# A change to a kernel

A Trainium2 kernel in raw Bass. Each change is traced through the code before it is run; then its result is given, and at the end why.

## The inputs

The reference program's inputs, by name, type and shape:

~~~text
x: float32 [16, 128, 256]
ctx_1024: float32 [16, 128, 128]
fside_BxSx2_0: float32 [16, 128, 2]
L0_xattn_Wq: float32 [256, 256]
L0_xattn_Wkv: float32 [128, 512]
L0_xattn_Wout: float32 [256, 256]
L0_xattn_bout: float32 [256]
L0_ffn_W1: float32 [1024, 256]
L0_ffn_b1: float32 [1024]
L0_ffn_W2: float32 [256, 1024]
L0_ffn_b2: float32 [256]
L0_ffn_s_act1: float32 [1]
L0_ffn_s_act2: float32 [1]
~~~

## The kernel

This version passes the check below. Parts that the changes do not touch are left out, as marked.

~~~python
import numpy as np
import concourse.bass as bass
from concourse import mybir
from contextlib import ExitStack
F32 = mybir.dt.float32
F32R = mybir.dt.float32r
BF16 = mybir.dt.bfloat16
I16 = mybir.dt.int16
I32 = mybir.dt.int32
ALU = mybir.AluOpType
ACT = mybir.ActivationFunctionType
AX = mybir.AxisListType
BATCH, TOK, DIM, CTX, HEADS, FFN = 16, 128, 256, 128, 32, 1024
HD = DIM // HEADS
GROUPS = HEADS // 4
DC = DIM // 128
FC = FFN // 128
EPS = 1e-5
SCALE = 1.0 / float(np.sqrt(np.float32(HD)))
QMIN, QMAX, HMAX = -8.0, 7.0, 15.0
ROPE_FREQ = float(np.float32(10000.0) ** np.float32(-0.5))
TWO_PI_HI = 6.28125
TWO_PI_MID = float(np.float32(2 * np.pi - 6.28125) - np.float32(2 * np.pi - 6.28125) % np.float32(2.0 ** -21))
TWO_PI_LO = float(2 * np.pi - 6.28125 - TWO_PI_MID)
SIN_LIMIT = 3.1415925
S_NORM, S_PROJ, S_STACK, S_MAX, S_ATT, S_OUT, S_FFN = range(7)
STEPS = BATCH + S_FFN
LOOP_FROM, LOOP_TO = S_FFN + 2, BATCH
XT, SQ0, MX1, QK, SQ1, XQ, AT1, H0, H1, VV, MX0, AT2, WO, SK0, SK1, YY = range(16)
PIECES = 16
PIECE_BANK = (0, 1, 2, 0, 1, 2, 0, 2, 1, 2, 1, 0, 0, 2, 1, 2)
EXPO = 4
LAG = 2
LOADS = ((0, 1), (1, 2), (2, 4), (4, 8), (8, 16))
NEG_ROW = 24
VREG = 3
class Step:
    def __init__(self, it, s, looped, held=None):
        self.it, self.s, self.looped = it, s, looped
        self.held = {} if held is None else held
    def value(self, per_turn, at):
        return self.held.get((per_turn, at), per_turn * self.it + at)
    def hold(self, eng, stage, per, k):
        if self.looped:
            key = (2 * per, per * (self.s - stage) + k)
            if key not in self.held:
                reg = eng.alloc_register()
                eng.reg_add(reg, key[0] * self.it, key[1])
                self.held[key] = eng.snap(reg)
    def has(self, stage):
        return self.looped or 0 <= self.s - stage < BATCH
    def ring(self, stage):
        return (self.s - stage) % 2
    def batch(self, stage):
        return self.value(2, self.s - stage) if self.looped else self.s - stage
    def wait(self, eng, sem, stage, per, k):
        at = per * (self.s - stage) + k
        if self.looped:
            assert at > 0
            eng.wait_ge(sem, self.value(2 * per, at))
        elif at > 0:
            eng.wait_ge(sem, at)
    def wait_dma(self, eng, sems, stage, per, back=0):
        sem = sems[self.ring(stage)]
        at = per * ((self.s - stage) // 2 + 1 - back)
        if self.looped:
            assert at > 0
            eng.wait_ge(sem, self.value(per, at))
        elif at > 0:
            eng.wait_ge(sem, at)
def run_steps(eng, body, hold=None):
    for s in range(LOOP_FROM):
        body(Step(0, s, False))
    with eng.Fori(0, (LOOP_TO - LOOP_FROM) // 2) as it:
        held = {}
        turn = [Step(it, LOOP_FROM + u, True, held) for u in range(2)]
        if hold:
            for st in turn:
                hold(st)
        for st in turn:
            body(st)
    for s in range(LOOP_TO, STEPS):
        body(Step(0, s, False))
def bcast(ap, axis, n):
    ap = ap.unsqueeze(axis)
    shape = list(ap.shape)
    shape[axis] = n
    return ap.broadcast_to(shape)
def xattn_ffn_kernel(nc, x, ctx_in, pos, wq_d, wkv_d, wout_d, bout_d, w1_d, b1_d, w2_d, b2_d, s1_d, s2_d, out_d):
    stack = ExitStack()
    with stack:
        def sb(name, shape, dt=F32):
            return stack.enter_context(nc.sbuf_tensor(name, shape, dt))
        def sem(name):
            return stack.enter_context(nc.semaphore(name))
        def sems(name, n=2):
            return [sem(f"{name}{i}") for i in range(n)]
        ident = sb("ident", [128, 128])
# ... lines 99 to 150 left out
        rot = sb("rot", [128, 2, 2 * DIM])
        q_rows = sb("q_rows", [128, 2, HEADS, 32])
        k_rows = sb("k_rows", [128, 2, HEADS, 32])
        q_comp = sb("q_comp", [128, 2, GROUPS, 128], F32R)
        k_stack = sb("k_stack", [128, 2, GROUPS, 128], F32R)
        q_diag = sb("q_diag", [128, 2, GROUPS, 512], F32R)
# ... lines 157 to 179 left out
        def bank(name):
            return stack.enter_context(nc.psum_tensor(name, [128, 512], F32))
        ps_max = [bank("ps_max0"), bank("ps_max1")]
        ps_exp = [bank("ps_exp0"), bank("ps_exp1")]
        ps_av = bank("ps_av")
        ps_misc = [bank(f"ps_misc{n}") for n in range(3)]
        loaded = sems("loaded", len(LOADS))
        c_loaded = sems("c_loaded")
        stored = sem("stored")
        early_loaded = sem("early_loaded")
        late_loaded = sem("late_loaded")
        diag_placed = sems("diag_placed")
        neg_placed = [sems("neg_placed_lo"), sems("neg_placed_hi")]
        id_ready = sem("id_ready")
        rope_step = sem("rope_step")
        ang_ready = sem("ang_ready")
        trig_ready = sem("trig_ready")
        wprep = sem("wprep")
        scales_ready = sem("scales_ready")
        bias_ready = sem("bias_ready")
        b1_cleared = sem("b1_cleared")
# ... lines 201 to 203 left out
        wT_in_psum = sem("wT_in_psum")
        wT_ready = sems("wT_ready")
        pads_ready = sem("pads_ready")
        zeros_ready = sem("zeros_ready")
# ... lines 208 to 218 left out
        hi_ready = sem("hi_ready")
        lo_ready = sem("lo_ready")
# ... lines 221 to 223 left out
        q_in_psum = sem("q_in_psum")
        q_ready = sem("q_ready")
        k_in_psum = sem("k_in_psum")
# ... lines 227 to 231 left out
        exp_scores = sem("exp_scores")
# ... lines 233 to 257 left out
        def copy_wT(eng, n):
            src = ps_exp[n % 2][:, 0:256].bitcast(BF16).rearrange("p (f c) -> p f c", f=4)
            which, c, quarter = n // 4, n // 2 % 2, n % 2
            fs = slice(4 * quarter, 4 * quarter + 4)
            dst = w1T[:, c, fs, :] if which == 0 else w2T[:, fs, 128 * c:128 * c + 128]
            return eng.tensor_copy(dst, src) if eng is nc.vector else eng.copy(dst, src)
        def copy_weights(eng, bank_n):
            for n in range(bank_n, 8, 2):
                eng.wait_ge(wT_in_psum, n + 1)
                copy_wT(eng, n).then_inc(wT_ready[bank_n], 1)
        out_pairs = out_d.rearrange("(k two) t d -> k t two d", two=2)
        def wait_loaded(eng, st, stage):
            if not st.looped:
                b = st.s - stage
                for n, (lo, hi) in enumerate(LOADS):
                    if lo == b or (st.s == LOOP_FROM - 1 and lo > b):
                        eng.wait_ge(loaded[n], 16)
        def all_rows(ap):
            return bcast(ap, 0, 128)
        @block.sync
        def _(sp):
            def load(n):
                lo, hi = LOADS[n]
                sp.dma_start(x_all[:, lo:hi, :], x[lo:hi].rearrange("b t d -> t b d")).then_inc(loaded[n], 16)
            def load_context(st):
                r, b = st.ring(S_NORM), st.batch(S_NORM)
                st.wait(sp, xT_in_psum, S_NORM, 1, -1)
                sp.dma_start(c_in[:, r, :], ctx_in[b]).then_inc(c_loaded[r], 16)
            def place_queries(st):
                r = st.ring(S_STACK)
                st.wait(sp, q_ready, S_STACK, 2, 2)
                st.wait(sp, exp_scores, S_STACK, GROUPS, -GROUPS)
                if not st.looped and st.s < S_STACK + 2:
                    sp.wait_ge(zeros_ready, r + 1)
                for j in range(4):
                    rows, cols = slice(32 * j, 32 * j + 32), slice(128 * j, 128 * j + 128)
                    sp.dma_start(q_diag[rows, r, :, cols].bitcast(F32), q_comp[rows, r, :, :].bitcast(F32))\
                      .then_inc(diag_placed[r], 16)
            def place_maxima(st, half, stage):
                r = st.ring(stage)
                st.wait(sp, mxT_ready, stage, 2, half + 1)
                for j in range(4):
                    row = 32 * j + NEG_ROW
                    dst = q_diag[row:row + 1, r, 4 * half:4 * half + 4, 128 * j:128 * j + 128]
                    sp.dma_start(dst.bitcast(F32), mxT[j:13 + j:4, r, half, :].bitcast(F32))\
                      .then_inc(neg_placed[half][r], 16)
            def store(st):
                st.wait(sp, y_ready, S_FFN, 1, 1)
                pair = st.value(1, (st.s - S_FFN) // 2)
                sp.dma_start(out_pairs[pair], y[:, :, :]).then_inc(stored, 16)
            def body(st):
                if st.has(S_NORM) and st.s > 0:
                    load_context(st)
                if st.has(S_ATT):
                    place_maxima(st, 1, S_ATT)
                if st.has(S_STACK):
                    place_queries(st)
                if st.has(S_MAX):
                    place_maxima(st, 0, S_MAX)
                if st.has(S_FFN) and st.ring(S_FFN) == 1:
                    store(st)
            load(0)
            load_context(Step(0, 0, False))
            for c in range(DC):
                sp.dma_start(wq[:, c, :], wq_d[128 * c:128 * c + 128, :]).then_inc(early_loaded, 16)
            sp.dma_start(wkv[:, :], wkv_d).then_inc(early_loaded, 16)
            load(1)
            sp.dma_start(w1[:, :, :], w1_d.rearrange("(c p) d -> p c d", p=128)).then_inc(late_loaded, 16)
            sp.dma_start(w2[:, :, :], w2_d.rearrange("(c p) f -> p c f", p=128)).then_inc(late_loaded, 16)
            load(2)
            late = [
# ... lines 329 to 331 left out
                (s_act[:, 0:1], all_rows(s1_d)),
                (s_act[:, 1:2], all_rows(s2_d)),
            ]
            sp.wait_ge(b1_cleared, 1)
            late += [(b1[32 * n:32 * n + FC, :], b1_d.rearrange("(c p) -> c p", p=128)) for n in range(3)]
            for dst, src in late:
                sp.dma_start(dst, src, allow_slow_non_contiguous=True).then_inc(late_loaded, 16)
            load(3)
            load(4)
            run_steps(sp, body, lambda st: st.hold(sp, S_STACK, GROUPS, -GROUPS))
            sp.wait_ge(stored, 16 * BATCH // 2)
        LATE = 16 * 10
        EARLY = 16 * 3
        POS = sem("pos_loaded")
        @block.gpsimd
        def _(pool):
            pool.memset(b1[:, :], 0.0).then_inc(b1_cleared, 1)
            pool.memset(ident[:, :], 0.0).then_inc(id_ready, 1)
            pool.wait_ge(id_ready, 1)
# ... lines 351 to 354 left out
            pool.wait_ge(id_ready, 4)
            pool.memset(q_rows[:, :, :, :], 0.0).then_inc(pads_ready, 1)
            pool.memset(k_rows[:, :, :, :], 0.0).then_inc(pads_ready, 1)
            pool.wait_ge(pads_ready, 2)
            pool.memset(k_rows[:, :, :, NEG_ROW:NEG_ROW + 1], -1.0).then_inc(pads_ready, 1)
            def clear_diagonal(r):
                pool.memset(q_diag[:, r, :, :].bitcast(I32), 0).then_inc(zeros_ready, 1)
            def fill_strips():
                pool.memset(v_strip[:, :, :, :], 0.0).then_inc(strips_ready, 1)
                pool.wait_ge(strips_ready, 1)
                for s in range(VREG):
                    for g in range(s, GROUPS, VREG):
                        ins = pool.memset(v_strip[:, :, 4 * g:4 * g + 4, 9 * s + HD:9 * s + HD + 1], 1.0)
                ins.then_inc(strips_ready, 1)
            def norm(st):
                r = st.ring(S_NORM)
                st.wait(pool, var1_ready, S_NORM, 1, 1)
                st.wait(pool, xn_ready, S_NORM, 1, -1)
                pool.tensor_tensor(rstd1[:, r, :], var1[:, r, :], minus_half[:, :], ALU.pow).then_inc(rstd1_ready, 1)
            def rotate(st):
                r = st.ring(S_PROJ)
                st.wait(pool, rope_terms, S_PROJ, 3, 3)
                st.wait(pool, hi_ready, S_PROJ, 2, -2)
                st.wait(pool, lo_ready, S_PROJ, 2, -2)
                pool.tensor_tensor(rot[:, r, :], by_cos[:, r, :], by_sin[:, r, :], ALU.add).then_inc(rot_ready, 1)
            def split_low(st):
                r = st.ring(S_PROJ)
                for n, (rows, at) in enumerate(((q_rows, 16), (k_rows, 8))):
                    st.wait(pool, hi_ready, S_PROJ, 2, n + 1)
                    src = rot[:, r, n * DIM:(n + 1) * DIM].rearrange("p (h d) -> p h d", d=HD)
                    pool.tensor_tensor(rows[:, r, :, at:at + HD], src, rows[:, r, :, 0:HD], ALU.subtract)\
                        .then_inc(lo_ready, 1)
            def place_values(st):
                r = st.ring(S_MAX)
                st.wait(pool, v_copied, S_MAX, 1, 1)
                st.wait(pool, av_done, S_MAX, GROUPS, -GROUPS)
                if not st.looped and st.s == S_MAX:
                    pool.wait_ge(strips_ready, 2)
                for region in range(3):
                    n = min(VREG, GROUPS - VREG * region)
                    h = 4 * VREG * region
                    strips = v_strip[:, r, h:h + 4 * n, :].rearrange("p (s i) c -> p s i c", s=n)
                    for s in range(n):
                        vals = v_comp[:, r, (h + 4 * s) * HD:(h + 4 * s + 4) * HD].rearrange("p (i d) -> p i d", d=HD)
                        nothing = bcast(zeros[:, 0:HD], 1, 4)
                        ins = pool.tensor_tensor(strips[:, s, :, 9 * s:9 * s + HD], vals, nothing, ALU.add)
                ins.then_inc(v_ready, 1)
            def residual_bias(st):
                r = st.ring(S_ATT)
                wait_loaded(pool, st, S_ATT)
                if not st.looped and st.s == S_ATT:
                    pool.wait_ge(late_loaded, LATE)
                st.wait(pool, x2_ready, S_ATT, 1, -1)
                pool.tensor_tensor(x_b[:, r, :], x_all[:, st.batch(S_ATT), :], bout[:, :], ALU.add).then_inc(x_b_ready, 1)
            def norm2(st):
                r = st.ring(S_OUT)
                st.wait(pool, var2_ready, S_OUT, 1, 1)
                st.wait(pool, xq_ready, S_OUT, 1, -1)
                pool.tensor_tensor(rstd2[:, r, :], var2[:, r, :], minus_half[:, :], ALU.pow).then_inc(rstd2_ready, 1)
            def output_bias(st):
                r = st.ring(S_OUT)
                st.wait(pool, x2_ready, S_OUT, 1, 1)
                st.wait(pool, y_ready, S_OUT, 1, -1)
                pool.tensor_tensor(x2_b[:, r, :], x2[:, r, :], b2q[:, :], ALU.add).then_inc(x2_b_ready, 1)
            def body(st):
                if not st.looped and st.s == 1:
                    clear_diagonal(1)
                    fill_strips()
                if not st.looped and st.s == 2:
                    pool.wait_ge(wmax_ready, 2)
                    pool.partition_all_reduce(wmax_all[:, :], wmax[:, :], 128, bass.bass_isa.ReduceOp.max)\
                        .then_inc(wmax_shared, 1)
                if not st.looped and st.s == S_OUT:
                    pool.wait_ge(bias_ready, 2)
                if st.has(S_PROJ):
                    rotate(st)
                    split_low(st)
                if st.has(S_ATT):
                    residual_bias(st)
                if st.has(S_MAX):
                    place_values(st)
                if not st.looped and st.s == 0:
                    clear_diagonal(0)
                if st.has(S_NORM):
                    norm(st)
                if st.has(S_OUT):
                    norm2(st)
                    output_bias(st)
            run_steps(pool, body)
        @block.scalar
        def _(act):
            act.dma_start(pos_sb[:, :, :], pos.rearrange("b t p -> t b p")).then_inc(POS, 16)
            act.wait_ge(id_ready, 2)
            act.copy(ident_bf[:, :], ident[:, :]).then_inc(ident_bf_ready, 1)
            act.wait_ge(ang_ready, 1)
            act.activation(trig[:, :, :], red[:, 3, :, :], ACT.Sin).then_inc(trig_ready, 1)
            def copy_xT(st):
                r = st.ring(S_PROJ)
                st.wait(act, xT_in_psum, S_PROJ, 1, 1)
                st.wait(act, v_in_psum, S_PROJ, 1, -1)
                act.copy(xT[:, r, :], ps_misc[PIECE_BANK[XT]][:, 0:DIM + CTX]).then_inc(xT_ready, 1)
            def split_high(st):
                r = st.ring(S_PROJ)
                st.wait(act, rot_ready, S_PROJ, 1, 1)
                if not st.looped and st.s == S_PROJ:
                    act.wait_ge(pads_ready, 3)
                st.wait(act, q_in_psum, S_PROJ, 2, -2)
                q = bcast(rot[:, r, 0:DIM].rearrange("p (h d) -> p h d", d=HD), 2, 2)
                q_out = q_rows[:, r, :, 0:2 * HD].bitcast(F32R).rearrange("p h (c d) -> p h c d", d=HD)
                act.copy(q_out, q).then_inc(hi_ready, 1)
                st.wait(act, k_in_psum, S_PROJ, 2, -2)
                k = bcast(rot[:, r, DIM:2 * DIM].rearrange("p (h d) -> p h d", d=HD), 2, 2)
                k_out = k_rows[:, r, :, :].bitcast(F32R).rearrange("p h (c d) -> p h c d", d=HD)[:, :, 0:3:2, :]
                act.copy(k_out, k).then_inc(hi_ready, 1)
            def copy_v(st):
                r = st.ring(S_PROJ)
                st.wait(act, v_in_psum, S_PROJ, 1, 1)
                st.wait(act, v_ready, S_PROJ, 1, -1)
                act.copy(v_comp[:, r, :], ps_misc[PIECE_BANK[VV]][:, 0:DIM]).then_inc(v_copied, 1)
            def copy_keys(st, half):
                r = st.ring(S_STACK)
                st.wait(act, k_in_psum, S_STACK, 2, half + 1)
                st.wait(act, exp_scores, S_STACK, GROUPS, 4 * half + 4 - 2 * GROUPS)
                act.copy(k_stack[:, r, 4 * half:4 * half + 4, :],
                         ps_misc[PIECE_BANK[(SK0, SK1)[half]]][:, :].rearrange("p (g t) -> p g t", g=4)).then_inc(k_ready, 1)
            def exponentials(st, g):
                st.wait(act, exp_scores, S_ATT, GROUPS, g + 1)
                st.wait(act, av_done, S_ATT, GROUPS, g + 1 - EXPO)
                act.activation(expo[:, g % EXPO, :], ps_exp[g % 2][:, :], ACT.Exp, scale=SCALE).then_inc(exp_done, 1)
            def copy_av(st):
                r = st.ring(S_OUT)
                st.wait(act, av_done, S_OUT, GROUPS, GROUPS)
                st.wait(act, attn_in_psum, S_OUT, 1, -1)
                act.copy(av[:, r, :], ps_av[:, 0:384]).then_inc(av_copied, 1)
            def copy_attnT(st):
                r = st.ring(S_OUT)
                st.wait(act, attnT_in_psum, S_OUT, 1, 1)
                st.wait(act, wo_in_psum, S_OUT, 1, -1)
                act.copy(attnT[:, r, :], ps_misc[PIECE_BANK[AT2]][:, 0:DIM]).then_inc(attnT_ready, 1)
            def copy_xqT(st):
                r = st.ring(S_FFN)
                st.wait(act, xqT_in_psum, S_FFN, 1, 1)
                st.wait(act, h_in_psum, S_FFN, 2, -2)
                act.copy(xqT[:, r, :], ps_misc[PIECE_BANK[XQ]][:, 0:DIM // 2].bitcast(BF16)).then_inc(xqT_ready, 1)
            def relu(st, half):
                r = st.ring(S_FFN)
                st.wait(act, h_in_psum, S_FFN, 2, half + 1)
                st.wait(act, hq_ready, S_FFN, 2, half - 3)
                if not st.looped and st.s == S_FFN and half == 0:
                    act.wait_ge(scales_ready, 1)
                act.activation(h_i[:, r, 4 * half:4 * half + 4, :].rearrange("p f t -> p (f t)"),
                               ps_misc[PIECE_BANK[(H0, H1)[half]]][:, :], ACT.Relu, scale=relu_scale[:, :])\
                   .then_inc(relu_done, 1)
            def body(st):
                for g in range(GROUPS):
                    if g == LAG and st.has(S_OUT):
                        copy_av(st)
                    if st.has(S_ATT):
                        exponentials(st, g)
                    if g == 0 and st.has(S_PROJ):
                        copy_xT(st)
                    if g == 2 and st.has(S_FFN):
                        copy_xqT(st)
                    if g == 3 and st.has(S_PROJ):
                        split_high(st)
                    if g == 4 and st.has(S_FFN):
                        relu(st, 0)
                    if g == 5 and st.has(S_FFN):
                        relu(st, 1)
                    if g == 5 and st.has(S_PROJ):
                        copy_v(st)
                    if g == 5 and st.has(S_OUT):
                        copy_attnT(st)
                    if g == 6 and st.has(S_STACK):
                        copy_keys(st, 0)
                    if g == 7 and st.has(S_STACK):
                        copy_keys(st, 1)
                if not st.looped and st.s == S_ATT - 1:
                    copy_weights(act, 1)
            run_steps(act, body)
        @block.vector
        def _(dve):
            steps = [0]
            def link(ins, chain):
                steps[0] += 1
                ins.then_inc(chain, 1)
                dve.wait_ge(chain, steps[0])
            def rope_tables():
                dve.wait_ge(POS, 16)
                for f, freq in enumerate((1.0, ROPE_FREQ)):
                    link(dve.tensor_scalar(ang[:, :, :, f], pos_sb[:, :, :], freq, None, ALU.mult), rope_step)
                angles = ang[:, :, :, :].rearrange("p b a f -> p (b a f)")
                for n in range(2):
                    link(dve.tensor_scalar(turns[:, n, :], angles, 1.0 / (2 * np.pi), 0.25 * n, ALU.mult, ALU.add), rope_step)
                    link(dve.tensor_copy(red[:, 0, n, :], turns[:, n, :]), rope_step)
                    link(dve.scalar_tensor_tensor(out=red[:, 1, n, :], in0=red[:, 0, n, :], scalar=-TWO_PI_HI, in1=angles,
                                                  op0=ALU.mult, op1=ALU.add), rope_step)
                    link(dve.scalar_tensor_tensor(out=red[:, 2, n, :], in0=red[:, 0, n, :], scalar=-TWO_PI_MID,
                                                  in1=red[:, 1, n, :], op0=ALU.mult, op1=ALU.add), rope_step)
                    link(dve.scalar_tensor_tensor(out=red[:, 1, n, :], in0=red[:, 0, n, :], scalar=-TWO_PI_LO,
                                                  in1=red[:, 2, n, :], op0=ALU.mult, op1=ALU.add), rope_step)
                    link(dve.tensor_scalar(red[:, 2, n, :], red[:, 1, n, :], 0.5 * np.pi * n, SIN_LIMIT, ALU.add, ALU.min),
                         rope_step)
                    link(dve.tensor_scalar(red[:, 3, n, :], red[:, 2, n, :], -SIN_LIMIT, None, ALU.max), rope_step)
                dve.wait_ge(rope_step, steps[0])
                dve.tensor_copy(red[:, 0, 0, 0:1], red[:, 3, 0, 0:1]).then_inc(ang_ready, 1)
                dve.wait_ge(trig_ready, 1)
                sine = trig[:, 0, :].rearrange("p (b f) -> p b f", b=BATCH)
                cosine = trig[:, 1, :].rearrange("p (b f) -> p b f", b=BATCH)
                dve.tensor_copy(cos8[:, :, :, 0], cosine)
                dve.tensor_copy(cos8[:, :, :, 1], cosine)
                dve.tensor_scalar(sin_neg[:, :, :], sine, -1.0, None, ALU.mult)
                link(dve.tensor_copy(sin_pos[:, :, :], sine), rope_step)
            w_flat = [w1[:, :, :].rearrange("p c d -> p (c d)"), w2[:, :, :].rearrange("p c f -> p (c f)")]
            def weight_maxima():
                dve.wait_ge(late_loaded, LATE)
                for n in range(2):
                    dve.tensor_reduce(out=wmax[:, n:n + 1], in_=w_flat[n], axis=AX.X, op=ALU.max,
                                      apply_absolute_value=True).then_inc(wmax_ready, 1)
            def quantise_weights(n):
                if n == 0:
                    steps[0] = 0
                    dve.wait_ge(wmax_shared, 1)
                    link(dve.reciprocal(r_wmax[:, :], wmax_all[:, :]), wprep)
                    link(dve.tensor_scalar(w_levels[:, :], r_wmax[:, :], QMAX, None, ALU.mult), wprep)
                link(dve.tensor_scalar(w_i[n][:, :], w_flat[n], w_levels[:, n:n + 1], None, ALU.mult), wprep)
                dve.tensor_scalar(w_q[n][:, :], w_i[n][:, :], QMIN, QMAX, ALU.max, ALU.min).then_inc(wq_ready, 1)
            def prepare_scales():
                link(dve.reciprocal(r_act[:, :], s_act[:, :]), wprep)
                link(dve.tensor_scalar(w_scale[:, :], wmax_all[:, :], 1.0 / QMAX, None, ALU.mult), wprep)
                link(dve.tensor_tensor(h_scale[:, :], w_scale[:, :], s_act[:, :], ALU.mult), wprep)
                link(dve.reciprocal(r_h_scale[:, :], h_scale[:, :]), wprep)
                dve.tensor_tensor(relu_scale[:, :], h_scale[:, 0:1], r_act[:, 1:2], ALU.mult).then_inc(scales_ready, 1)
            def prepare_biases():
# ... lines 589 to 599 left out
                link(dve.tensor_reduce(out=chunk_of_row[:, :],
                                       in_=ident[0:96, 0:96].rearrange("p (n f) -> p f n", n=3)[:, 0:FC, :],
                                       axis=AX.X, op=ALU.max), wprep)
                dve.tensor_copy(chunk_ones[:, :, :], bcast(chunk_of_row[:, :], 2, 128)).then_inc(bias_ready, 1)
            def norm1_stats(st):
                r = st.ring(S_NORM)
                wait_loaded(dve, st, S_NORM)
                dve.bn_stats(bn1[:, r, :], x_all[:, st.batch(S_NORM), :]).then_inc(ln1_step, 1)
            def norm1_moments(st):
                r = st.ring(S_NORM)
                dve.bn_aggr(mv1[:, r, :], bn1[:, r, :]).then_inc(ln1_step, 1)
                st.wait(dve, ln1_step, S_NORM, 2, 2)
                st.wait(dve, rstd1_ready, S_NORM, 1, -1)
                dve.tensor_scalar(var1[:, r, :], mv1[:, r, 1:2], EPS, None, ALU.add).then_inc(var1_ready, 1)
            def norm1(st):
                r = st.ring(S_NORM)
                st.wait(dve, rstd1_ready, S_NORM, 1, 1)
                st.wait(dve, xT_in_psum, S_NORM, 1, -1)
                dve.tensor_scalar(xn[:, r, :], x_all[:, st.batch(S_NORM), :], mv1[:, r, 0:1], rstd1[:, r, :],
                                  ALU.subtract, ALU.mult).then_inc(xn_ready, 1)
            def rope(st):
                r, b = st.ring(S_PROJ), st.batch(S_PROJ)
                st.wait(dve, qk_in_psum, S_PROJ, 1, 1)
                st.wait(dve, rot_ready, S_PROJ, 1, -1)
                ps = ps_misc[PIECE_BANK[QK]][:, :]
                cos_b = bcast(cos8[:, b, :, :].rearrange("p f c -> p (f c)"), 1, 2 * HEADS)
                dve.tensor_tensor(by_cos[:, r, :].rearrange("p (h d) -> p h d", d=HD),
                                  ps.rearrange("p (h d) -> p h d", d=HD), cos_b, ALU.mult).then_inc(rope_terms, 1)
                pairs_in = ps.rearrange("p (h f c) -> p h f c", f=4, c=2)
                pairs_out = by_sin[:, r, :].rearrange("p (h f c) -> p h f c", f=4, c=2)
                for c, s in enumerate((sin_neg, sin_pos)):
                    dve.tensor_tensor(pairs_out[:, :, :, c], pairs_in[:, :, :, 1 - c],
                                      bcast(s[:, b, :], 1, 2 * HEADS), ALU.mult).then_inc(rope_terms, 1)
            def copy_queries(st, half):
                r = st.ring(S_STACK)
                st.wait(dve, q_in_psum, S_STACK, 2, half + 1)
                st.wait_dma(dve, diag_placed, S_STACK, 64, back=1)
                dve.tensor_copy(q_comp[:, r, 4 * half:4 * half + 4, :],
                                ps_misc[PIECE_BANK[(SQ0, SQ1)[half]]][:, :].rearrange("p (g t) -> p g t", g=4))\
                   .then_inc(q_ready, 1)
            def maxima(st, g):
                r = st.ring(S_MAX)
                st.wait(dve, max_scores, S_MAX, GROUPS, g + 1)
                if g == 0:
                    st.wait(dve, mx_in_psum, S_MAX, 2, -2)
                dve.tensor_reduce(out=mx[:, r, 4 * g:4 * g + 4],
                                  in_=ps_max[g % 2][:, :].rearrange("p (h k) -> p h k", h=4),
                                  axis=AX.X, op=ALU.max).then_inc(max_done, 1)
            def copy_maxima(st, half, stage):
                r = st.ring(stage)
                st.wait(dve, mx_in_psum, stage, 2, half + 1)
                st.wait_dma(dve, neg_placed[half], stage, 64, back=1)
                dve.tensor_copy(mxT[:, r, half, :], ps_misc[PIECE_BANK[(MX0, MX1)[half]]][0:16, 0:128]).then_inc(mxT_ready, 1)
            def normalise(st):
                r = st.ring(S_OUT)
# ... lines 655 to 657 left out
                for region in range(3):
                    n = min(VREG, GROUPS - VREG * region)
                    cols = ps_misc[PIECE_BANK[AT1]][:, 128 * region:128 * region + 128].rearrange("p (i c) -> p i c", i=4)
                    sums = cols[:, :, 0:9 * n].rearrange("p i (s d) -> p s i d", d=9)[:, :, :, HD:HD + 1]
                    h = 4 * VREG * region
                    ins = dve.reciprocal(r_sum[:, r, h:h + 4 * n].rearrange("p (s i d) -> p s i d", s=n, d=1), sums)
# ... lines 664 to 674 left out
            def residual(st):
# ... lines 676 to 678 left out
                st.wait(dve, x2_b_ready, S_OUT, 1, -1)
                dve.tensor_tensor(x2[:, r, :], ps_misc[PIECE_BANK[WO]][:, 0:DIM], x_b[:, r, :], ALU.add).then_inc(x2_ready, 1)
                st.wait(dve, x2_ready, S_OUT, 1, 1)
                dve.bn_stats(bn2[:, r, :], x2[:, r, :]).then_inc(ln2_step, 1)
            def norm2_moments(st):
                r = st.ring(S_OUT)
                dve.bn_aggr(mv2[:, r, :], bn2[:, r, :]).then_inc(ln2_step, 1)
                st.wait(dve, ln2_step, S_OUT, 2, 2)
                st.wait(dve, rstd2_ready, S_OUT, 1, -1)
                dve.tensor_scalar(var2[:, r, :], mv2[:, r, 1:2], EPS, None, ALU.add).then_inc(var2_ready, 1)
            def quantise_x(st):
                r = st.ring(S_FFN)
                st.wait(dve, rstd2_ready, S_FFN, 1, 1)
                dve.tensor_scalar(xn2[:, r, :], x2[:, r, :], mv2[:, r, 0:1], rstd2[:, r, :],
                                  ALU.subtract, ALU.mult).then_inc(xq_step, 1)
                st.wait(dve, xq_step, S_FFN, 2, 1)
                dve.tensor_scalar(xq_i[:, r, :], xn2[:, r, :], r_act[:, 0:1], None, ALU.mult).then_inc(xq_step, 1)
# ... lines 696 to 698 left out
            def clip_h(st, half):
                r = st.ring(S_FFN)
                fs = slice(4 * half, 4 * half + 4)
                st.wait(dve, relu_done, S_FFN, 2, half + 1)
                st.wait(dve, y_in_psum, S_FFN, 1, -1)
                dve.tensor_scalar(hq[:, r, fs, :], h_i[:, r, fs, :], 0.0, HMAX, ALU.max, ALU.min).then_inc(hq_ready, 1)
            def output(st):
                r = st.ring(S_FFN)
                st.wait(dve, y_in_psum, S_FFN, 1, 1)
                st.wait(dve, x2_b_ready, S_FFN, 1, 1)
                st.wait_dma(dve, [stored, stored], S_FFN, 16, back=1)
                dve.scalar_tensor_tensor(out=y[:, r, :], in0=ps_misc[PIECE_BANK[YY]][:, 0:DIM], scalar=h_scale[:, 1:2],
                                         in1=x2_b[:, r, :], op0=ALU.mult, op1=ALU.add).then_inc(y_ready, 1)
            def body(st):
                for g in range(GROUPS):
                    if g == 5 and st.has(S_NORM):
                        st.wait(dve, ln1_step, S_NORM, 2, 1)
                    if g == 7 and st.has(S_OUT):
                        st.wait(dve, ln2_step, S_OUT, 2, 1)
                    if st.has(S_MAX):
                        maxima(st, g)
                    if g == 0 and st.has(S_STACK):
                        copy_queries(st, 0)
                    if g == 0 and st.has(S_FFN):
                        quantise_x(st)
                    if g == 1 and st.has(S_ATT):
                        copy_maxima(st, 1, S_ATT)
                    if g == 1 and st.has(S_PROJ):
                        rope(st)
                    if g == 2 and st.has(S_STACK):
                        copy_queries(st, 1)
                    if g == 3 and st.has(S_OUT):
                        normalise(st)
                    if g == 4 and st.has(S_NORM):
                        norm1_stats(st)
                    if g == 5 and st.has(S_NORM):
                        norm1_moments(st)
                    if g == 5 and not st.looped and st.s == 0:
                        rope_tables()
                    if g == 5 and st.has(S_MAX):
                        copy_maxima(st, 0, S_MAX)
                    if g == 5 and st.has(S_FFN):
                        clip_h(st, 0)
                    if g == 6 and st.has(S_NORM):
                        norm1(st)
                    if g == 6 and st.has(S_FFN):
                        clip_h(st, 1)
                    if g == 6 and st.has(S_OUT):
                        residual(st)
                    if g == 7 and st.has(S_OUT):
                        norm2_moments(st)
                    if g == 7 and st.has(S_FFN):
                        output(st)
                if not st.looped and st.s == 1:
                    weight_maxima()
                if not st.looped and st.s == 2:
                    quantise_weights(0)
                if not st.looped and st.s == 3:
                    quantise_weights(1)
                    copy_weights(dve, 0)
                    prepare_scales()
                if not st.looped and st.s == 4:
                    prepare_biases()
            run_steps(dve, body)
        @block.tensor
        def _(pe):
            def mm(out, lhsT, rhs, start=True, stop=True, **kw):
                return pe.matmul(out, lhsT, rhs, start=start, stop=stop, skip_group_check=True, **kw)
            def transpose(out, in_, idn):
                return mm(out, in_, idn, is_transpose=True)
# ... lines 769 to 786 left out
            def transpose_x(st):
                ps, r = claim(st, XT), st.ring(S_PROJ)
                st.wait(pe, xn_ready, S_PROJ, 1, 1)
                st.wait_dma(pe, c_loaded, S_PROJ, 16)
                for c in range(DC):
                    transpose(ps[:, 128 * c:128 * c + 128], xn[:, r, 128 * c:128 * c + 128], ident[:, :])
                transpose(ps[:, DIM:DIM + CTX], c_in[:, r, :], ident[:, :]).then_inc(xT_in_psum, 1)
            def project_qk(st):
                ps, r = claim(st, QK), st.ring(S_PROJ)
                st.wait(pe, xT_ready, S_PROJ, 1, 1)
                for c in range(DC):
                    mm(ps[:, 0:DIM], xT[:, r, 128 * c:128 * c + 128], wq[:, c, :], c == 0, c == DC - 1)
                mm(ps[:, DIM:2 * DIM], xT[:, r, DIM:DIM + CTX], wkv[:, 0:DIM]).then_inc(qk_in_psum, 1)
            def project_v(st):
                ps, r = claim(st, VV), st.ring(S_PROJ)
                mm(ps[:, 0:DIM], xT[:, r, DIM:DIM + CTX], wkv[:, DIM:2 * DIM]).then_inc(v_in_psum, 1)
            def transpose_rows(st, piece, rows, in_psum, ready, half):
                ps, r = claim(st, piece), st.ring(S_STACK)
                st.wait(pe, lo_ready, S_STACK, 2, ready)
                for g in range(4):
                    h = 4 * (4 * half + g)
                    ins = transpose(ps[:, 128 * g:128 * g + 128], rows[:, r, h:h + 4, :].rearrange("p h c -> p (h c)"),
                                    ident[:, :])
                ins.then_inc(in_psum, 1)
            def scores_for_max(st, g):
                r = st.ring(S_MAX)
                if g == 0:
                    st.wait_dma(pe, diag_placed, S_MAX, 64)
                if g % 4 == 0:
                    st.wait(pe, k_ready, S_MAX, 2, g // 4 + 1)
                st.wait(pe, max_done, S_MAX, GROUPS, g - 1)
                keys = k_stack[:, r, g, :].bitcast(BF16).rearrange("p (t w) -> p t w", w=2)[:, :, 1]
                queries = q_diag[:, r, g, :].bitcast(BF16).rearrange("p (t w) -> p t w", w=2)[:, :, 1]
                for i in range(4):
                    ins = mm(ps_max[g % 2][:, 128 * i:128 * i + 128], queries[:, 128 * i:128 * i + 128], keys)
                ins.then_inc(max_scores, 1)
            def transpose_maxima(st, half, stage, piece):
                ps, r = claim(st, piece), st.ring(stage)
                st.wait(pe, max_done, stage, GROUPS, 4 * half + 4)
                transpose(ps[0:16, 0:128], mx[:, r, 16 * half:16 * half + 16], ident[:, :]).then_inc(mx_in_psum, 1)
            def scores_for_exp(st, g):
                r = st.ring(S_ATT)
                if g % 4 == 0:
                    st.wait_dma(pe, neg_placed[g // 4], S_ATT, 64)
                st.wait(pe, exp_done, S_ATT, GROUPS, g - 1)
                mm(ps_exp[g % 2][:, :], k_stack[:, r, g, :], q_diag[:, r, g, :]).then_inc(exp_scores, 1)
            def weigh_values(st, g, stage):
                r = st.ring(stage)
                st.wait(pe, exp_done, stage, GROUPS, g + 1)
                if g == 0:
                    st.wait(pe, v_ready, stage, 1, 1)
# ... lines 838 to 844 left out
            def transpose_av(st):
                ps, r = claim(st, AT1), st.ring(S_OUT)
                st.wait(pe, av_copied, S_OUT, 1, 1)
                for c in range(3):
                    ins = transpose(ps[:, 128 * c:128 * c + 128], av[:, r, 128 * c:128 * c + 128], ident[:, :])
                ins.then_inc(attn_in_psum, 1)
            def transpose_attn(st):
                ps, r = claim(st, AT2), st.ring(S_OUT)
                st.wait(pe, attn_ready, S_OUT, 1, 1)
                for c in range(DC):
                    ins = transpose(ps[:, 128 * c:128 * c + 128], attn[:, r, 128 * c:128 * c + 128], ident[:, :])
                ins.then_inc(attnT_in_psum, 1)
            def project_out(st):
                ps, r = claim(st, WO), st.ring(S_OUT)
                st.wait(pe, attnT_ready, S_OUT, 1, 1)
                for c in range(DC):
                    ins = mm(ps[:, 0:DIM], attnT[:, r, 128 * c:128 * c + 128], wout[:, c, :], c == 0, c == DC - 1)
                ins.then_inc(wo_in_psum, 1)
            def transpose_xq(st):
                ps, r = claim(st, XQ), st.ring(S_FFN)
                st.wait(pe, xq_ready, S_FFN, 1, 1)
                for c in range(DC):
                    ins = transpose(ps[:, 64 * c:64 * c + 64].bitcast(BF16), xq[:, r, 128 * c:128 * c + 128],
                                    ident_bf[:, :])
                ins.then_inc(xqT_in_psum, 1)
            def hidden(st, half, piece):
                ps, r = claim(st, piece), st.ring(S_FFN)
                if not st.looped and st.s == S_FFN and half == 0:
                    pe.wait_ge(bias_ready, 2)
                mm(ps[:, :], b1_stack[:, :], chunk_ones[:, 4 * half:4 * half + 4, :].rearrange("p f t -> p (f t)"),
                   True, False)
                st.wait(pe, xqT_ready, S_FFN, 1, 1)
                for f in range(4):
                    for c in range(DC):
                        ins = mm(ps[:, 128 * f:128 * f + 128], w1T[:, c, 4 * half + f, :],
                                 xqT[:, r, 128 * c:128 * c + 128], False, c == DC - 1)
                ins.then_inc(h_in_psum, 1)
            def project_y(st):
                ps, r = claim(st, YY), st.ring(S_FFN)
                st.wait(pe, hq_ready, S_FFN, 2, 2)
                for f in range(FC):
                    ins = mm(ps[:, 0:DIM], hq[:, r, f, :], w2T[:, f, :], f == 0, f == FC - 1)
                ins.then_inc(y_in_psum, 1)
# ... lines 888 to 901 left out
            def body(st):
# ... lines 903 to 907 left out
                for g in range(GROUPS):
                    if st.has(S_MAX):
                        scores_for_max(st, g)
                    if st.has(S_ATT):
                        scores_for_exp(st, g)
                    if g == 0 and st.has(S_PROJ):
                        transpose_x(st)
                    if g == 0 and st.has(S_STACK):
                        transpose_rows(st, SQ0, q_rows, q_in_psum, 1, 0)
                    if g == 1 and st.has(S_ATT):
                        transpose_maxima(st, 1, S_ATT, MX1)
                    if g == 1 and st.has(S_PROJ):
                        project_qk(st)
                    if g == 2 and st.has(S_STACK):
                        transpose_rows(st, SQ1, q_rows, q_in_psum, 1, 1)
                    if g == 2 and st.has(S_FFN):
                        transpose_xq(st)
                    if g == 3 and st.has(S_OUT):
                        transpose_av(st)
                    if g == 3 and st.has(S_FFN):
                        hidden(st, 0, H0)
                    if g == 4 and st.has(S_FFN):
                        hidden(st, 1, H1)
                    if g == 4 and st.has(S_PROJ):
                        project_v(st)
                    if g == 5 and st.has(S_MAX):
                        transpose_maxima(st, 0, S_MAX, MX0)
                    if g == 5 and st.has(S_OUT):
                        transpose_attn(st)
                    if g == 6 and st.has(S_OUT):
                        project_out(st)
                    if g == 6 and st.has(S_STACK):
                        transpose_rows(st, SK0, k_rows, k_in_psum, 2, 0)
                    if g == 7 and st.has(S_STACK):
                        transpose_rows(st, SK1, k_rows, k_in_psum, 2, 1)
                    if g == 7 and st.has(S_FFN):
                        project_y(st)
                    if g < LAG and st.has(S_OUT):
                        weigh_values(st, GROUPS - LAG + g, S_OUT)
                    if g >= LAG and st.has(S_ATT):
                        weigh_values(st, g - LAG, S_ATT)
                if not st.looped and st.s == S_ATT - 1:
                    transpose_weights()
            run_steps(pe, body)
_INS = ['x', 'ctx_1024', 'fside_BxSx2_0', 'L0_xattn_Wq', 'L0_xattn_Wkv', 'L0_xattn_Wout', 'L0_xattn_bout',
        'L0_ffn_W1', 'L0_ffn_b1', 'L0_ffn_W2', 'L0_ffn_b2', 'L0_ffn_s_act1', 'L0_ffn_s_act2']
def kernel(**inputs):
# ... lines 955 to 960 left out
    for name in _INS:
        a = _np.ascontiguousarray(inputs[name])
        arrays[f"in_{name}_dram"] = a
        args.append(nc.dram_tensor(f"in_{name}_dram", a.shape, _mybir.dt.from_np(a.dtype), kind="ExternalInput").ap())
    args.append(nc.dram_tensor("out_dram", (BATCH, TOK, DIM), _mybir.dt.float32, kind="ExternalOutput").ap())
# ... lines 966 to 969 left out
~~~

## The check

Each version is built for the chip and then run in the instruction-level simulator with its race detector on. The run must end, and the outputs must be finite and agree with the reference within bounds. A version can fail by a data race, a semaphore race, a deadlock, NaN or inf, wrong values, a read of memory that it has not written, or a refusal by the build. The simulator fills memory that was never written with NaN and refuses most reads of bytes that still belong to an earlier tile.

## Change 1, to the kernel above

~~~diff
--- before.py
+++ after.py
@@ -26,9 +26,9 @@
 S_NORM, S_PROJ, S_STACK, S_MAX, S_ATT, S_OUT, S_FFN = range(7)
 STEPS = BATCH + S_FFN
 LOOP_FROM, LOOP_TO = S_FFN + 2, BATCH
-XT, SQ0, MX1, QK, SQ1, XQ, AT1, H0, H1, VV, MX0, AT2, WO, SK0, SK1, YY = range(16)
+XT, SQ0, MX1, QK, SQ1, XQ, AT1, H0, H1, MX0, AT2, VV, WO, SK0, SK1, YY = range(16)
 PIECES = 16
-PIECE_BANK = (0, 1, 2, 0, 1, 2, 0, 2, 1, 2, 1, 0, 0, 2, 1, 2)
+PIECE_BANK = (0, 1, 2, 0, 1, 2, 0, 2, 1, 0, 0, 2, 0, 1, 1, 2)
 EXPO = 4
 LAG = 2
 LOADS = ((0, 1), (1, 2), (2, 4), (4, 8), (8, 16))
@@ -188,7 +188,7 @@
         stored = sem("stored")
         early_loaded = sem("early_loaded")
         late_loaded = sem("late_loaded")
-        diag_placed = sems("diag_placed")
+        diag_placed = [sems("diag_placed_lo"), sems("diag_placed_hi")]
         neg_placed = [sems("neg_placed_lo"), sems("neg_placed_hi")]
         id_ready = sem("id_ready")
         rope_step = sem("rope_step")
@@ -283,16 +283,17 @@
                 r, b = st.ring(S_NORM), st.batch(S_NORM)
                 st.wait(sp, xT_in_psum, S_NORM, 1, -1)
                 sp.dma_start(c_in[:, r, :], ctx_in[b]).then_inc(c_loaded[r], 16)
-            def place_queries(st):
+            def place_queries(st, half):
                 r = st.ring(S_STACK)
-                st.wait(sp, q_ready, S_STACK, 2, 2)
-                st.wait(sp, exp_scores, S_STACK, GROUPS, -GROUPS)
-                if not st.looped and st.s < S_STACK + 2:
+                gs = slice(4 * half, 4 * half + 4)
+                st.wait(sp, q_ready, S_STACK, 2, half + 1)
+                st.wait(sp, exp_scores, S_STACK, GROUPS, 4 * half + 4 - 2 * GROUPS)
+                if not st.looped and half == 0 and st.s < S_STACK + 2:
                     sp.wait_ge(zeros_ready, r + 1)
                 for j in range(4):
                     rows, cols = slice(32 * j, 32 * j + 32), slice(128 * j, 128 * j + 128)
-                    sp.dma_start(q_diag[rows, r, :, cols].bitcast(F32), q_comp[rows, r, :, :].bitcast(F32))\
-                      .then_inc(diag_placed[r], 16)
+                    sp.dma_start(q_diag[rows, r, gs, cols].bitcast(F32), q_comp[rows, r, gs, :].bitcast(F32))\
+                      .then_inc(diag_placed[half][r], 16)
             def place_maxima(st, half, stage):
                 r = st.ring(stage)
                 st.wait(sp, mxT_ready, stage, 2, half + 1)
@@ -311,9 +312,11 @@
                 if st.has(S_ATT):
                     place_maxima(st, 1, S_ATT)
                 if st.has(S_STACK):
-                    place_queries(st)
+                    place_queries(st, 0)
                 if st.has(S_MAX):
                     place_maxima(st, 0, S_MAX)
+                if st.has(S_STACK):
+                    place_queries(st, 1)
                 if st.has(S_FFN) and st.ring(S_FFN) == 1:
                     store(st)
             load(0)
@@ -338,7 +341,10 @@
                 sp.dma_start(dst, src, allow_slow_non_contiguous=True).then_inc(late_loaded, 16)
             load(3)
             load(4)
-            run_steps(sp, body, lambda st: st.hold(sp, S_STACK, GROUPS, -GROUPS))
+            def hold(st):
+                for half in range(2):
+                    st.hold(sp, S_STACK, GROUPS, 4 * half + 4 - 2 * GROUPS)
+            run_steps(sp, body, hold)
             sp.wait_ge(stored, 16 * BATCH // 2)
         LATE = 16 * 10
         EARLY = 16 * 3
@@ -377,13 +383,13 @@
                 st.wait(pool, hi_ready, S_PROJ, 2, -2)
                 st.wait(pool, lo_ready, S_PROJ, 2, -2)
                 pool.tensor_tensor(rot[:, r, :], by_cos[:, r, :], by_sin[:, r, :], ALU.add).then_inc(rot_ready, 1)
-            def split_low(st):
+            def split_low(st, n):
                 r = st.ring(S_PROJ)
-                for n, (rows, at) in enumerate(((q_rows, 16), (k_rows, 8))):
-                    st.wait(pool, hi_ready, S_PROJ, 2, n + 1)
-                    src = rot[:, r, n * DIM:(n + 1) * DIM].rearrange("p (h d) -> p h d", d=HD)
-                    pool.tensor_tensor(rows[:, r, :, at:at + HD], src, rows[:, r, :, 0:HD], ALU.subtract)\
-                        .then_inc(lo_ready, 1)
+                rows, at = (q_rows, k_rows)[n], (16, 8)[n]
+                st.wait(pool, hi_ready, S_PROJ, 2, n + 1)
+                src = rot[:, r, n * DIM:(n + 1) * DIM].rearrange("p (h d) -> p h d", d=HD)
+                pool.tensor_tensor(rows[:, r, :, at:at + HD], src, rows[:, r, :, 0:HD], ALU.subtract)\
+                    .then_inc(lo_ready, 1)
             def place_values(st):
                 r = st.ring(S_MAX)
                 st.wait(pool, v_copied, S_MAX, 1, 1)
@@ -426,17 +432,19 @@
                         .then_inc(wmax_shared, 1)
                 if not st.looped and st.s == S_OUT:
                     pool.wait_ge(bias_ready, 2)
+                if st.has(S_MAX):
+                    place_values(st)
+                if st.has(S_ATT):
+                    residual_bias(st)
                 if st.has(S_PROJ):
                     rotate(st)
-                    split_low(st)
-                if st.has(S_ATT):
-                    residual_bias(st)
-                if st.has(S_MAX):
-                    place_values(st)
+                    split_low(st, 0)
                 if not st.looped and st.s == 0:
                     clear_diagonal(0)
                 if st.has(S_NORM):
                     norm(st)
+                if st.has(S_PROJ):
+                    split_low(st, 1)
                 if st.has(S_OUT):
                     norm2(st)
                     output_bias(st)
@@ -453,19 +461,15 @@
                 st.wait(act, xT_in_psum, S_PROJ, 1, 1)
                 st.wait(act, v_in_psum, S_PROJ, 1, -1)
                 act.copy(xT[:, r, :], ps_misc[PIECE_BANK[XT]][:, 0:DIM + CTX]).then_inc(xT_ready, 1)
-            def split_high(st):
+            def split_high(st, n):
                 r = st.ring(S_PROJ)
                 st.wait(act, rot_ready, S_PROJ, 1, 1)
                 if not st.looped and st.s == S_PROJ:
                     act.wait_ge(pads_ready, 3)
-                st.wait(act, q_in_psum, S_PROJ, 2, -2)
-                q = bcast(rot[:, r, 0:DIM].rearrange("p (h d) -> p h d", d=HD), 2, 2)
-                q_out = q_rows[:, r, :, 0:2 * HD].bitcast(F32R).rearrange("p h (c d) -> p h c d", d=HD)
-                act.copy(q_out, q).then_inc(hi_ready, 1)
-                st.wait(act, k_in_psum, S_PROJ, 2, -2)
-                k = bcast(rot[:, r, DIM:2 * DIM].rearrange("p (h d) -> p h d", d=HD), 2, 2)
-                k_out = k_rows[:, r, :, :].bitcast(F32R).rearrange("p h (c d) -> p h c d", d=HD)[:, :, 0:3:2, :]
-                act.copy(k_out, k).then_inc(hi_ready, 1)
+                st.wait(act, (q_in_psum, k_in_psum)[n], S_PROJ, 2, -2)
+                src = bcast(rot[:, r, n * DIM:(n + 1) * DIM].rearrange("p (h d) -> p h d", d=HD), 2, 2)
+                rows = (q_rows, k_rows)[n][:, r, :, :].bitcast(F32R).rearrange("p h (c d) -> p h c d", d=HD)
+                act.copy(rows[:, :, 0:2, :] if n == 0 else rows[:, :, 0:3:2, :], src).then_inc(hi_ready, 1)
             def copy_v(st):
                 r = st.ring(S_PROJ)
                 st.wait(act, v_in_psum, S_PROJ, 1, 1)
@@ -515,16 +519,18 @@
                         copy_xT(st)
                     if g == 2 and st.has(S_FFN):
                         copy_xqT(st)
-                    if g == 3 and st.has(S_PROJ):
-                        split_high(st)
+                    if g == 3 and st.has(S_FFN):
+                        relu(st, 0)
+                    if g == 4 and st.has(S_PROJ):
+                        split_high(st, 0)
                     if g == 4 and st.has(S_FFN):
-                        relu(st, 0)
-                    if g == 5 and st.has(S_FFN):
                         relu(st, 1)
+                    if g == 5 and st.has(S_OUT):
+                        copy_attnT(st)
                     if g == 5 and st.has(S_PROJ):
                         copy_v(st)
-                    if g == 5 and st.has(S_OUT):
-                        copy_attnT(st)
+                    if g == 6 and st.has(S_PROJ):
+                        split_high(st, 1)
                     if g == 6 and st.has(S_STACK):
                         copy_keys(st, 0)
                     if g == 7 and st.has(S_STACK):
@@ -633,7 +639,7 @@
             def copy_queries(st, half):
                 r = st.ring(S_STACK)
                 st.wait(dve, q_in_psum, S_STACK, 2, half + 1)
-                st.wait_dma(dve, diag_placed, S_STACK, 64, back=1)
+                st.wait_dma(dve, diag_placed[half], S_STACK, 64, back=1)
                 dve.tensor_copy(q_comp[:, r, 4 * half:4 * half + 4, :],
                                 ps_misc[PIECE_BANK[(SQ0, SQ1)[half]]][:, :].rearrange("p (g t) -> p g t", g=4))\
                    .then_inc(q_ready, 1)
@@ -735,7 +741,7 @@
                         norm1_moments(st)
                     if g == 5 and not st.looped and st.s == 0:
                         rope_tables()
-                    if g == 5 and st.has(S_MAX):
+                    if g == 4 and st.has(S_MAX):
                         copy_maxima(st, 0, S_MAX)
                     if g == 5 and st.has(S_FFN):
                         clip_h(st, 0)
@@ -810,9 +816,8 @@
                 ins.then_inc(in_psum, 1)
             def scores_for_max(st, g):
                 r = st.ring(S_MAX)
-                if g == 0:
-                    st.wait_dma(pe, diag_placed, S_MAX, 64)
                 if g % 4 == 0:
+                    st.wait_dma(pe, diag_placed[g // 4], S_MAX, 64)
                     st.wait(pe, k_ready, S_MAX, 2, g // 4 + 1)
                 st.wait(pe, max_done, S_MAX, GROUPS, g - 1)
                 keys = k_stack[:, r, g, :].bitcast(BF16).rearrange("p (t w) -> p t w", w=2)[:, :, 1]
@@ -928,12 +933,12 @@
                         hidden(st, 0, H0)
                     if g == 4 and st.has(S_FFN):
                         hidden(st, 1, H1)
-                    if g == 4 and st.has(S_PROJ):
-                        project_v(st)
-                    if g == 5 and st.has(S_MAX):
+                    if g == 4 and st.has(S_MAX):
                         transpose_maxima(st, 0, S_MAX, MX0)
                     if g == 5 and st.has(S_OUT):
                         transpose_attn(st)
+                    if g == 5 and st.has(S_PROJ):
+                        project_v(st)
                     if g == 6 and st.has(S_OUT):
                         project_out(st)
                     if g == 6 and st.has(S_STACK):
~~~

### Trace

1. The hunks, in order.
 - Constants: piece order becomes XT0, SQ0 1, MX1 2, QK 3, SQ1 4, XQ 5, AT1 6, H0 7, H1 8, MX0 9, AT2 10, VV 11, WO 12, SK0 13, SK1 14, YY 15. Banks are (0,1,2,0,1,2,0,2,1,0,0,2,0,1,1,2).
 - `diag_placed` becomes two pairs of semaphores, by half and ring.
 - SP: `place_queries` takes a half and is called around `place_maxima(st, 0, S_MAX)`; `hold` covers two values.
 - Pool: `split_low(st, n)` is split and the body reordered.
 - Act: `split_high(st, n)` is split; relu, copy_attnT and copy_v are reordered.
 - DVE: `copy_queries` waits on its half; `copy_maxima(0)` moves to g==4.
 - PE: `scores_for_max` waits per half; MX0 moves to g==4; project_v moves to g==5, after AT2.

2. Banks. Old: MX0 bank 1, AT2 0, VV 2, WO 0, SK0 2, SK1 1, YY 2. New: MX0 0, AT2 0, VV 2, WO 0, SK0 1, SK1 1, YY 2. Bank 0 sequence: XT, QK, AT1, MX0, AT2, WO. Bank 1: SQ0, SQ1, H1, SK0, SK1. Bank 2: MX1, XQ, H0, VV, YY. `claim` is in lines 769 to 786 left out; it presumably works from piece order, and the table of who frees each piece is unseen. The PE issue order must match piece order: g0 XT, SQ0; g1 MX1, QK; g2 SQ1, XQ; g3 AT1, H0; g4 H1, MX0; g5 AT2, VV; g6 WO, SK0; g7 SK1, YY. It matches the enum 0 to 15.

3. Does `claim` waiting on the previous piece of the bank deadlock? Consider each pair. MX0 (g4) needs AT1 read by DVE normalise (g3): DVE issues normalise at g3, before copy_maxima at g4. AT2 (g5) needs MX0 copied at DVE g4, and also `attn_ready` from normalise. WO (g6) needs AT2 copied by Act g5. Next XT needs WO read by DVE residual g6. SK0 (g6) needs H1 read by Act relu(1), now g4. SK1 needs SK0 copied by Act at g6. SQ0 of the next step needs SK1 copied by Act g7. VV (g5) needs H0 read by Act relu(0), g3. YY needs VV copied by Act g5. MX1 of the next step needs YY read by DVE output g7.

4. PE at g7: SK1 claim waits for SK0's `copy_keys(st,0)`. That waits `k_in_psum` half 0 of SK0 and `exp_scores` at 4*0+4−16 relative to S_STACK: value 8(s−2)−12. In Act's order, at g6, exponentials(6) comes first, needing exp_scores of g=6 of S_ATT, which PE issues at g6 before SK0. Then split_high(st,1) needs rot_ready and k_in_psum −2. Fine. `transpose_rows(SK0)` waits lo_ready S_STACK 2,2, from the previous step's projection. That is split_low(1) of the earlier step, issued by Pool in that step.
 Act g7: exponentials(7) needs exp_scores g7, which PE issues at g7 before SK1. Then copy_keys(1) waits SK1. Its exp_scores wait is 8(s−2)+8−16 = 8(s−2)−8, everything through batch s−4, and S_ATT in step s is that batch s−4... S_ATT=4, batch s−4 has cumulative 8(s−4)+8 = 8(s−3). The wait is 8(s−3), all of batch s−4, through g7 of this step: issued before SK1. It is as before.

5. SP waits. `place_queries(st,0)` in step s: q_ready 2(s−2)+1, DVE copy at g0; exp_scores 8(s−2)−12 = 8(s−4)+4: batch s−4 groups 0..3, processed this step at g 0..3. Writing q_diag ring (s−2)%2, groups 0..3, last read by scores_for_exp of batch s−4 groups 0..3. Same ring, closed. Half 1 waits 8(s−4)+8, all eight exp_scores of this step, g7. Old wait was −8: 8(s−3) also. So the second half is after PE g7 of step s.

6. SP order: place_maxima(1,S_ATT), place_queries(0), place_maxima(0,S_MAX), place_queries(1). Is there a cycle? place_maxima(1,S_ATT) waits DVE copy at g1. PE scores_for_exp g4 in this step waits for neg_placed[1]. place_queries(0) waits exp g3; fine. place_maxima(0,S_MAX) waits mxT_ready 2(s−3)+1, DVE g4; needed next step g0. place_queries(1) waits exp g7 of this step, then is needed by scores_for_max at g4 of the next step. Next step load_context comes behind: waits xT_in_psum s, from S_NORM −1: count s−1... it covers batch s−2's transpose, done. Then place_maxima(1,S_ATT) next. No cycle.

7. Semaphore race on the split: does `place_maxima(0,S_MAX)` write its row into q_diag after queries of that batch have landed? Row 24 of each 32-row block lies inside `rows = slice(32j, 32j+32)`, which place_queries also writes (q_comp carries zeros or padding there). The neg row must land after the queries' DMA of the same batch. Old: mxT depended on max_scores, which depended on diag_placed. For half 0, S_MAX batch b: mxT half 0 ready depends on max_scores 0..3, which waited diag_placed[0]=64 per ring. Closed. For half 1: depends on groups 4..7, each after diag_placed[1]. Closed, and the read of row 24 by scores_for_max is before mxT: max_done chain gives that for maxima.

8. `wait_dma(pe, diag_placed[g//4], S_MAX, 64)`: at = 64*((s−3)//2+1). Increments per half per ring per batch: 4*16. Matches. Could increments of two batches mix in one semaphore? Batch b+2's half-0 queries wait q_ready for b+2, whose copy_queries waited diag_placed[half] back=1, all 64 of b. At s=2, at = 64*(0+1−1)=0, no wait. Closed. q_comp half 0 overwritten only when its own DMA has landed: same wait. PE's own wait for b is met before b+2's DMAs: those need exp_scores of b, which follow PE's max. DVE's wait for 64·k precedes its own release of q_ready. Closed.

9. zeros: `half == 0 and st.s < S_STACK + 2` waits zeros_ready r+1 at s=2 (1) and s=3 (2). Half 1 comes later on the same queue, and sequencer waits precede its issue. Pool's clear_diagonal(0) at s=0, (1) at s=1. Two increments on one engine, and memset 1 could be ordered only by Pool; unchanged.

10. hold keys: place_queries loop waits `value(16, 8(s−2)+4·half−12)`; s=9: half 0 44, half 1 48. key=(2*8, 8*(s−2)+k) matches. Previously one register per looped step, now two. Four registers; no limit is shown in the code, and the Trainium skill does not say.

11. Pool reorder. Old order: rotate, split_low both, residual, place_values, norm, norm2. New: place_values, residual, rotate, split_low(0), norm, split_low(1), norm2, output_bias.
 - place_values at step s waits v_copied s−2 (batch s−3, projected at step s−2): ready. And av_done 8(s−3)−8, all of batch s−4... count 8(s−4): batches through s−5. weigh_values of batch s−5 (S_OUT) happens at PE g0,g1 of step s. PE weigh_values g=0 of batch s−4 waits v_ready s−3, done in the previous step. No cycle.
 Does place_values first delay anything circularly? It waits PE g1 of step s. PE g0,g1 need exp_done from Act, and at g1 project_qk needs xT_ready from Act. transpose_x needs xn_ready of the previous step: norm was in the prior Pool step. claim XT needs residual of step s−1. Fine. 
 - residual_bias waits x2_ready of S_ATT −1: count s−4 = batch s−5, which is S_OUT of this step, DVE g6! Count: at=1*(s−4)−1 = s−5, so batches through s−6, prior step. Fine.
 - rotate waits rope_terms, DVE g1; hi/lo −2 satisfied by earlier ones.
 - split_low(0) waits Act g4 split_high(0). norm waits var1_ready, DVE g5. split_low(1) waits Act g6 split_high(1).

12. Is there a cycle: DVE norm1 at g6 needs rstd1 from Pool norm, which needs split_low(0), hence Act at g4. Act g4 needs exponentials(4), PE scores_for_exp(4), exp_done(3−..). PE g4 needs hidden, H1 claim, max_done(3) from DVE g3. DVE g5 copy needs PE g4. Before DVE g6: DVE g5 clip_h(0) needs relu(0), Act g3. PE g5 transpose_attn needs DVE normalise. PE g6: scores_for_max(6) needs max_done 5; WO needs Act copy_attnT at g5. Act g6 split_high(1) needs k_in_psum −2: count 2(s−1)−2, batch s−3 keys in step s−1. Fine. Then norm2 waits var2_ready DVE g7, which needs residual at DVE g6 and norm1 at g6; norm1 needs Pool norm, before split_low(1). residual waits x2_b_ready −1, previous step. DVE g7 output waits x2_b_ready for S_FFN batch, previous step. Closed.

13. Act g3: relu(0) waits h_in_psum; PE hidden(0) is at g3 after scores_for_exp(3). PE g3 first needs AT1 with av_copied (Act g2), claims AT1's predecessor QK, read by rope at DVE g1. hidden(0) waits xqT_ready, Act g2. relu(0) claim for H0: predecessor XQ copied. relu wait hq_ready half−3, prior. PE exp_done at g4 needs Act exponentials(2)..., g−1=3 i.e. exp 0..2. Closed. PE g4 weigh_values(2) needs exp_done 3. PE g5 needs exp 0..3, weigh 3 exp 3. Act exp(3) precedes relu(0). PE max at g4 needs diag_placed[1] from previous step and k_ready.
 Act g4: split_high(0) waits rot_ready from Pool, which waits place_values and rope. relu(1) then. PE H1 claims bank 1 predecessor SQ1, DVE copy g2. DVE clip_h(1) at g6 needs relu(1) Act g4. PE g5: project_v claims VV, predecessor H0 relu(0). Act g5 copy_attnT: PE g5 AT2 needs MX0 copied by DVE g4. DVE copy_maxima(0) waits neg_placed[0] back=1 for batch s−5, and mx_in_psum 2(s−3)+1.

14. mx_in_psum order: at step s, MX1 of batch s−4 at g1 gives 2(s−4)+2; MX0 of s−3 at g4 gives 2(s−3)+1. transpose_maxima(0) waits max_done 4: DVE maxima(3), before g4. At DVE g4: maxima(4) waits PE scores_for_max(4), which PE issues before MX0. Closed. `mx` columns 0..15 done. maxima g==0 waits mx_in_psum −2, batch s−5. Closed.

15. q_rows/k_rows hazards: SQ1 reads q_rows ring (s−2) while split_high writes ring (s−1); other ring last read by batch s−3. Closed by the −2 waits. transpose_rows q waits lo_ready 2(s−2)+1, k 2(s−2)+2. lo order on Pool n=0, then 1. hi_ready: wait for n=0 count 2(s−1)+1, n=1 +2, in order on Act. Pool rotate overwriting rot ring: waits hi and lo −2: batch s−3 finished. xT overwrite: `copy_xT` waits v_in_psum −1: xT ring 2 deep, and project_v now at g5 of the prior step; count s−2. Closed. xT is read by project_v at g5 with no rewait; unchanged ring.
 v_comp: copy_v waits v_ready −1: count s−2, meaning batch s−3 in this step, Pool place_values first. Closed, earlier than before.

16. Startup. s=1: Pool clear_diagonal(1), fill_strips, then rotate waits rope. At s=2 Pool waits wmax_ready from DVE's end of step 1. DVE step 1: norm1 waits Pool norm step 1, before it. DVE step 2 end: quantise_weights(0) waits wmax_shared; Pool precedes. At s=S_OUT Pool waits bias_ready, DVE end s=4: fine. At s=0 Pool: clear_diagonal, norm. At s=3 place_values waits strips. At s=4 residual_bias waits late_loaded, already met by DVE. transpose_weights at s=3 is left out: it uses ps_exp, unaffected.

17. Tail: s=16 on; `has` of missing stages. Bank predecessors that don't exist at the tail depend on claim, left out. The Act `copy_xT` etc skipped. The unseen table in claim (piece → semaphore) was untouched by the diff, so does it index by name or by position? That is unprinted. A position-indexed list would be wrong now, but names are printed everywhere else. It stays open.

18. First-written F32R operands: `rows` bitcast over the full 32 columns, `[:, :, 0:2, :]` takes columns 0..15, same as before. For k, c in {0,2}: columns 0..7, 16..23, same. Engine reads legal. PSUM sizes of pieces fit a bank.

19. Race on the neg row and `q_comp` with low padding, and k_stack: copy_keys(0) waits 8(s−4)+4 exp reads; scores_for_max of the same ring finished earlier. q_diag half 0 overwrite: the last max read of batch s−4 was in the previous step, and exp reads come later on PE. Closed. Half 0 neg DMA for batch s−4 landed before exp read. Closed.

20. Weighing. Of the left-out parts, body, kernel, normalise, prepare_biases, quantise_x, residual, transpose_weights and weigh_values are not guessed at, and `claim` is only presumed to work from piece order. Riskiest new access is the early half-0 write of `q_diag`, closed by `exp_scores` at 8(s−4)+4 and `diag_placed[half]`. The order of engines shows no cycle, and no printed line fails. The forecast is a pass, with the unseen `claim` as the remaining doubt.

Verdict before the run: it passes the check (chance of passing: 83 in 100).

### Result

The version passed the check.

## Why change 1 passed

A near version deadlocked:

~~~text
DeadlockException: Deadlock detected!
simulate(): machine quiescent with 7 timeline(s) still parked — deadlock:
  Core 0: PL waits for ACT, ACT waits for PL.
  The program has branches, so an instruction said to be still to come may never run.
  Core 0: PL is stuck at I-438 (TensorTensor, kernel.py:391): hi_ready (Sem145) is 5 and must be >= 6. ACT I-801 (TensorCopy, kernel.py:470) would add 1, but comes 2 instructions after I-798, where ACT is stuck; 14 more instructions would add to it.
[cut]
~~~

From that version to this one:

~~~diff
--- before.py
+++ after.py
@@ -384,11 +384,11 @@
                 st.wait(pool, lo_ready, S_PROJ, 2, -2)
                 pool.tensor_tensor(rot[:, r, :], by_cos[:, r, :], by_sin[:, r, :], ALU.add).then_inc(rot_ready, 1)
-            def split_low(st):
+            def split_low(st, n):
                 r = st.ring(S_PROJ)
-                for n, (rows, at) in enumerate(((q_rows, 16), (k_rows, 8))):
-                    st.wait(pool, hi_ready, S_PROJ, 2, n + 1)
-                    src = rot[:, r, n * DIM:(n + 1) * DIM].rearrange("p (h d) -> p h d", d=HD)
-                    pool.tensor_tensor(rows[:, r, :, at:at + HD], src, rows[:, r, :, 0:HD], ALU.subtract)\
-                        .then_inc(lo_ready, 1)
+                rows, at = (q_rows, k_rows)[n], (16, 8)[n]
+                st.wait(pool, hi_ready, S_PROJ, 2, n + 1)
+                src = rot[:, r, n * DIM:(n + 1) * DIM].rearrange("p (h d) -> p h d", d=HD)
+                pool.tensor_tensor(rows[:, r, :, at:at + HD], src, rows[:, r, :, 0:HD], ALU.subtract)\
+                    .then_inc(lo_ready, 1)
             def place_values(st):
                 r = st.ring(S_MAX)
@@ -433,15 +433,17 @@
                 if not st.looped and st.s == S_OUT:
                     pool.wait_ge(bias_ready, 2)
+                if st.has(S_MAX):
+                    place_values(st)
+                if st.has(S_ATT):
+                    residual_bias(st)
                 if st.has(S_PROJ):
                     rotate(st)
-                    split_low(st)
-                if st.has(S_ATT):
-                    residual_bias(st)
-                if st.has(S_MAX):
-                    place_values(st)
+                    split_low(st, 0)
                 if not st.looped and st.s == 0:
                     clear_diagonal(0)
                 if st.has(S_NORM):
                     norm(st)
+                if st.has(S_PROJ):
+                    split_low(st, 1)
                 if st.has(S_OUT):
                     norm2(st)
~~~

The easiest break is between Pool and ScalarE, since `split_high(st, 1)` now sits at g 6, after `copy_v` at g 5. `copy_v` waits `v_ready` at `S_PROJ, 1, -1`; at s=3 that is 1, the count that `place_values` of batch 0 gives in that same step. In this version Pool calls `place_values(st)` before `rotate` and `split_low`, so the count arrives without needing the key half of `split_high`.

The near version kept `split_low(st)` whole and ahead of `place_values`. Its n=1 wait is `hi_ready` 2·(3−1)+2 = 6. The message shows 5: the query half had been counted. I-801, the `act.copy` of `split_high` that would add the sixth, stands 2 instructions behind I-798, where ACT waits for PL. That wait is likely `copy_v`'s `v_ready` ≥ 1; the printed message names no semaphore for ACT. So `split_low` waits for `split_high(st, 1)`, behind `copy_v`, behind `place_values`, behind `split_low`.

The kernel before the change had the same Pool order, but `split_high` issued both halves at g 3, before `copy_v`. The rule comes from the code: each engine's waits block what follows on that engine. The message confirms the PL and ACT cycle.

On a chip. No chip run of this version is shown, and a pass in the simulator leaves that open.

The trace in hindsight. The forecast was right. Step 15 decided it: "Pool place_values first" closes `copy_v`'s wait for `v_ready` s−2. Step 12, the cycle check, did not follow that edge.

Step 6, "count s−1... it covers batch s−2's transpose": for the next step the value is s, covering batch s−1, transposed in step s. Step 12, "DVE g5 copy needs PE g4": `copy_maxima(st, 0, S_MAX)` is now at g 4. Step 12, "residual waits x2_b_ready −1, previous step": the value is s−6, batch s−7, counted in step s−2. Step 15, "project_v now at g5 of the prior step; count s−2": the count s−2 that `copy_xT` waits for covers batch s−3, whose `project_v` is in step s−2, not in the prior step. None of them alters the finding.

Steps 2, 3 and 17 rested on the unprinted `claim`. The pass settles step 10's doubt about registers and, in the simulator only, step 17's about its table.

To carry over. When one engine's paired work is split and its second half moves behind another wait, recompute that wait for the first step with a positive value, and check that its producer does not stand behind a consumer of the moved half on the other engine.
